# Reordering the start-up phase across the scalar, vector and tensor engines: WK transposes, first layer norm, xn transposes and WQ splits

A Trainium2 kernel in raw Bass, reviewed for correctness before it was run.

## The reference

~~~python
import numpy as np
import jax
import jax.numpy as jnp
def _softmax(x, axis=-1):
    return jax.nn.softmax(x, axis=axis)
def _gelu(x):
    return jax.nn.gelu(x, approximate=True)
def _silu(x):
    return jax.nn.silu(x)
def _sigmoid(x):
    return jax.nn.sigmoid(x)
def _layernorm(x, axis=-1, eps=1e-05):
    m = jnp.mean(x, axis=axis, keepdims=True)
    v = jnp.var(x, axis=axis, keepdims=True)
    return (x - m) / jnp.sqrt(v + eps)
def _scatter_add(tgt, idx, src, axis=0):
    return tgt.at[idx].add(src)
def _segment_sum(src, seg, n):
    return jax.ops.segment_sum(src, seg, n)
kernel_name = 'mk_perceiver_d1_seqx_r4_ac92ac'
def setup_inputs(seed: int=0):
    np.random.seed(seed)
    _w = jnp.asarray
    def _rec_inputs():
        import jax
        import jax.numpy as jnp
        _rk = jax.random.key(seed)
        x = -0.0002928 + 1 * jax.random.normal(jax.random.fold_in(_rk, 1), (8, 64, 256), jnp.float32)
        _lenS = 64 - jax.random.randint(jax.random.fold_in(_rk, 7), (8,), 0, max(1, 64 // 4) + 1, jnp.int32)
        _lenS2 = 1601 - jax.random.randint(jax.random.fold_in(_rk, 8), (8,), 0, max(1, 1601 // 4) + 1, jnp.int32)
        _ctx_1024P = jax.random.normal(jax.random.fold_in(_rk, 11), (8, 16, 256), jnp.float32)
        _ctx_1024c = jax.random.dirichlet(jax.random.fold_in(_rk, 511), 0.3 * jnp.ones((16,), jnp.float32), (8, 1601))
        _ctx_1024t = jnp.einsum('bsk,bkd->bsd', _ctx_1024c, _ctx_1024P)
        _ctx_1024t = _ctx_1024t * jax.lax.rsqrt(jnp.mean(jnp.square(_ctx_1024t)) + 1e-12) * 0.953939
        ctx_1024 = -1.39393e-06 + 0.999914 * (_ctx_1024t + 0.3 * jax.random.normal(jax.random.fold_in(_rk, 611), (8, 1601, 256), jnp.float32))
        return (x, ctx_1024)
    x, ctx_1024 = _rec_inputs()
    def _L0_xattn_setup():
        import jax, jax.numpy as jnp
        import numpy as np
        import math
        D_MODEL = 256
        HEADS = 16
        DK = 64
        DV = 64
        key = jax.random.key(seed)
        ks = jax.random.split(key, 8)
        N, QL, KL = (2, 512, 512)
        s = 1.0 / math.sqrt(D_MODEL)
        return {'Q': jax.random.normal(ks[0], (N, QL, D_MODEL), jnp.float32), 'K': jax.random.normal(ks[1], (N, KL, D_MODEL), jnp.float32), 'V': jax.random.normal(ks[2], (N, KL, D_MODEL), jnp.float32), 'WQ': jax.random.normal(ks[3], (D_MODEL, HEADS * DK), jnp.float32) * s, 'WK': jax.random.normal(ks[4], (D_MODEL, HEADS * DK), jnp.float32) * s, 'WV': jax.random.normal(ks[5], (D_MODEL, HEADS * DV), jnp.float32) * s, 'WO': jax.random.normal(ks[6], (HEADS * DV, D_MODEL), jnp.float32) * (1.0 / math.sqrt(HEADS * DV)), 'bO': jnp.zeros((D_MODEL,), jnp.float32)}
    _L0_xattn_all = _L0_xattn_setup()
    _L0_xattn_in = {k: v for k, v in _L0_xattn_all.items() if k in ('WQ', 'WK', 'WV', 'WO', 'bO')}
    del _L0_xattn_all
    def _L0_attn_setup():
        import jax, jax.numpy as jnp
        import numpy as np
        B, S, D = (2, 512, 256)
        H, P = (16, 64)
        NUM_OUT = 256
        key = jax.random.key(seed)
        ks = jax.random.split(key, 9)
        sc = 0.05
        return {'x': jax.random.normal(ks[0], (B, S, D), jnp.float32), 'q_w': jax.random.normal(ks[1], (H, P, D), jnp.float32) * sc, 'q_b': jax.random.normal(ks[2], (H, 1, P), jnp.float32) * sc, 'k_w': jax.random.normal(ks[3], (H, P, D), jnp.float32) * sc, 'k_b': jax.random.normal(ks[4], (H, 1, P), jnp.float32) * sc, 'v_w': jax.random.normal(ks[5], (H, P, D), jnp.float32) * sc, 'v_b': jax.random.normal(ks[6], (H, 1, P), jnp.float32) * sc, 'l_w': jax.random.normal(ks[7], (NUM_OUT, P * H), jnp.float32) * sc, 'l_b': jax.random.normal(ks[8], (1, NUM_OUT), jnp.float32) * sc}
    _L0_attn_all = _L0_attn_setup()
    _L0_attn_in = {k: v for k, v in _L0_attn_all.items() if k in ('q_w', 'q_b', 'k_w', 'k_b', 'v_w', 'v_b', 'l_w', 'l_b')}
    del _L0_attn_all
    def _L0_ffn_setup():
        import jax, jax.numpy as jnp
        import numpy as np
        DIM = 256
        HIDDEN = 768
        SCALE = 1.0 / 127.0
        def _dequant(w_int, dtype):
            return w_int.astype(dtype) * jnp.asarray(SCALE, dtype)
        key = jax.random.key(seed)
        k_x, k_g, k_u, k_d = jax.random.split(key, 4)
        x = jax.random.normal(k_x, (4, 512, DIM), dtype=jnp.float32)
        w_gate = jax.random.randint(k_g, (HIDDEN, DIM), -127, 128, dtype=jnp.int32)
        w_up = jax.random.randint(k_u, (HIDDEN, DIM), -127, 128, dtype=jnp.int32)
        w_down = jax.random.randint(k_d, (DIM, HIDDEN), -127, 128, dtype=jnp.int32)
        return {'x': x, 'w_gate': w_gate, 'w_up': w_up, 'w_down': w_down}
    _L0_ffn_all = _L0_ffn_setup()
    _L0_ffn_in = {k: v for k, v in _L0_ffn_all.items() if k in ('w_gate', 'w_up', 'w_down')}
    del _L0_ffn_all
    return {'x': x, 'ctx_1024': ctx_1024, 'L0_xattn_WQ': _L0_xattn_in['WQ'], 'L0_xattn_WK': _L0_xattn_in['WK'], 'L0_xattn_WV': _L0_xattn_in['WV'], 'L0_xattn_WO': _L0_xattn_in['WO'], 'L0_xattn_bO': _L0_xattn_in['bO'], 'L0_attn_q_w': _L0_attn_in['q_w'], 'L0_attn_q_b': _L0_attn_in['q_b'], 'L0_attn_k_w': _L0_attn_in['k_w'], 'L0_attn_k_b': _L0_attn_in['k_b'], 'L0_attn_v_w': _L0_attn_in['v_w'], 'L0_attn_v_b': _L0_attn_in['v_b'], 'L0_attn_l_w': _L0_attn_in['l_w'], 'L0_attn_l_b': _L0_attn_in['l_b'], 'L0_ffn_w_gate': _L0_ffn_in['w_gate'], 'L0_ffn_w_up': _L0_ffn_in['w_up'], 'L0_ffn_w_down': _L0_ffn_in['w_down']}
def reference(x, ctx_1024, L0_xattn_WQ, L0_xattn_WK, L0_xattn_WV, L0_xattn_WO, L0_xattn_bO, L0_attn_q_w, L0_attn_q_b, L0_attn_k_w, L0_attn_k_b, L0_attn_v_w, L0_attn_v_b, L0_attn_l_w, L0_attn_l_b, L0_ffn_w_gate, L0_ffn_w_up, L0_ffn_w_down):
    import jax
    import jax.numpy as jnp
    def _L0_xattn_ref(Q, K, V, WQ, WK, WV, WO, bO):
        import jax, jax.numpy as jnp
        import numpy as np
        import math
        D_MODEL = 256
        HEADS = 16
        DK = 64
        DV = 64
        N, ql, _ = Q.shape
        kl = K.shape[1]
        q = (Q @ WQ).reshape(N, ql, HEADS, DK)
        k = (K @ WK).reshape(N, kl, HEADS, DK)
        v = (V @ WV).reshape(N, kl, HEADS, DV)
        compat = jnp.einsum('nqhk,nlhk->nhql', q, k) / math.sqrt(DK)
        weights = jax.nn.softmax(compat, axis=3)
        attn = jnp.einsum('nhqk,nkhv->nqhv', weights, v).reshape(N, ql, HEADS * DV)
        return attn @ WO + bO
    def _L0_attn_ref(x, q_w, q_b, k_w, k_b, v_w, v_b, l_w, l_b):
        import jax, jax.numpy as jnp
        import numpy as np
        B, S, D = (2, 512, 256)
        H, P = (16, 64)
        NUM_OUT = 256
        q = jnp.einsum('bsd,hpd->bhsp', x, q_w) + q_b
        k = jnp.einsum('bsd,hpd->bhsp', x, k_w) + k_b
        v = jnp.einsum('bsd,hpd->bhsp', x, v_w) + v_b
        scores = jnp.einsum('bhqp,bhkp->bhqk', q, k) / jnp.sqrt(jnp.float32(P))
        attn = jax.nn.softmax(scores, axis=2)
        ctx = jnp.einsum('bhqk,bhkp->bqhp', attn, v)
        concat = ctx.reshape(ctx.shape[0], ctx.shape[1], H * P)
        out = concat @ l_w.T + l_b
        return out
    def _L0_ffn_ref(x, w_gate, w_up, w_down):
        import jax, jax.numpy as jnp
        import numpy as np
        DIM = 256
        HIDDEN = 768
        SCALE = 1.0 / 127.0
        def _dequant(w_int, dtype):
            return w_int.astype(dtype) * jnp.asarray(SCALE, dtype)
        wg = _dequant(w_gate, x.dtype)
        wu = _dequant(w_up, x.dtype)
        wd = _dequant(w_down, x.dtype)
        gate = jnp.einsum('bsd,hd->bsh', x, wg)
        up = jnp.einsum('bsd,hd->bsh', x, wu)
        h = jax.nn.silu(gate) * up
        return jnp.einsum('bsh,dh->bsd', h, wd)
    x = x + _L0_xattn_ref(_layernorm(x, axis=-1), ctx_1024, ctx_1024, L0_xattn_WQ, L0_xattn_WK, L0_xattn_WV, L0_xattn_WO, L0_xattn_bO)
    x = x + _L0_attn_ref(_layernorm(x, axis=-1), L0_attn_q_w, L0_attn_q_b, L0_attn_k_w, L0_attn_k_b, L0_attn_v_w, L0_attn_v_b, L0_attn_l_w, L0_attn_l_b)
    x = x + _L0_ffn_ref(_layernorm(x, axis=-1), L0_ffn_w_gate, L0_ffn_w_up, L0_ffn_w_down)
    return x
_drawn_inputs = setup_inputs
def setup_inputs(seed=0):
    import zlib
    import numpy as np
    out = dict(_drawn_inputs(seed))
    spreads = {'L0_xattn_bO': (0.0, 0.1)}
    factors = {}
    for name, (base, spread) in spreads.items():
        noise = np.random.default_rng([zlib.crc32(name.encode()), seed]).standard_normal(out[name].shape)
        drawn = base * np.exp(spread * noise) if base else spread * noise
        out[name] = jnp.asarray(drawn.astype(out[name].dtype))
    for name, factor in factors.items():
        out[name] = (out[name] * factor).astype(out[name].dtype)
    return out
~~~

## The kernel before

This version passed the check below.

Parts that the change does not touch are left out, as marked.

~~~python
from contextlib import ExitStack
import concourse.bass as bass
from concourse import mybir
F32 = mybir.dt.float32
F32R = mybir.dt.float32r
I32 = mybir.dt.int32
ALU = mybir.AluOpType
ACT = mybir.ActivationFunctionType
AX = mybir.AxisListType
P = 128
EPS = 1e-5
SBUF_START = 16512
def perceiver_layer(nc, x, ctx, WQ, WK, WV, WO, bO, q_w, q_b, k_w, k_b, v_w, v_b, l_w, l_b,
                    w_gate, w_up, w_down, out):
    NB, SQ, D = x.shape
    SL = ctx.shape[1]
    HD = WQ.shape[1]
    KD = D // P
    NT = HD // P
    DH = P // 2
    TOK = NB * SQ
    NI = TOK // P
    HT = TOK // 2
    G = NB * NT
    JF = SL // P
    JR = SL - JF * P
    NJ = JF + 1
    NC = 4
    CW = (SL - 1) // NC
    CL = (NC - 1) * CW
    SLP = NC * CW + 2
    HID = w_gate.shape[0]
    NM = HID // P
    SCALE = float(DH) ** -0.5
    assert NC * CW + 1 == SL and CW % 2 == 0 and SQ == DH and 0 < JR < P and NT == 8
    GROUPS = [(0, 4), (4, 8), (8, 12), (12, NJ)]
    CTG = [(0, 2), (2, 4), (4, 6), (6, 8), (8, 10), (10, 11), (11, 12), (12, NJ)]
    NG, NCT = len(GROUPS), len(CTG)
    RING = NT * NG + NCT
    CT_STEP = NT - 2
    CT_AT = (0, 1, 5, 8, 11)
    CT_EARLY = len(CT_AT)
    CT_NEED = [next(i for i, c in enumerate(CTG) if c[1] * P >= min((n + 1) * CW + 2 * (n == NC - 1), JF * P + 1)) + 1
               for n in range(NC)]
    place = [SBUF_START]
    def sb(name, shape, dt=F32, at=None):
# ... lines 47 to 53 left out
        return nc.alloc_sbuf_tensor_at(name, shape, dt, offset=at)
    ident = sb("ident", [P, P])
    xs = sb("xs", [P, NI, D])
    bo_row = sb("bo_row", [P, D])
# ... lines 58 to 79 left out
    WQs = sb("WQs", [P, KD, HD], at=heads_at)
    WKs = sb("WKs", [P, KD, HD], at=heads_at + 4 * KD * HD)
    WVs = sb("WVs", [P, KD, HD])
    WVs_end = place[0]
    wo_at = place[0]
    WKT = sb("WKT", [P, NT, D])
# ... lines 86 to 133 left out
    with ExitStack() as es:
        ps = es.enter_context(nc.psum_tensor("ps", [P, 8, 512], F32))
        SC, TP, ACC, MISC = 0, 4, 6, 7
        QB = [SC, SC + 1, SC + 2, SC + 3, SC, SC + 1, ACC, TP + 1]
        XT = [TP, SC, SC]
        HEAD_BANKS = [(2, 3, 0, 1), (4, 5, 6, 7), (0, 1, 6, 7), (2, 3, 4, 5)]
        SELF_BANK = [4, 6, 0, 2]
        Y_BANK = [[0, 1, 2, 3], [4, 5, 6, 7], [4, 5, 6, 7]]
        def sem(name):
            return es.enter_context(nc.semaphore(name))
        x_loaded, wv_loaded = [sem(f"x_loaded{i}") for i in range(NI)], sem("wv_loaded")
        wq_loaded, wk_loaded = ([sem(f"{w}_loaded{c}") for c in range(4)] for w in ("wq", "wk"))
        raw_loaded, rows_loaded, wo_loaded, nat_loaded, f_loaded = (
            sem("raw_loaded"), sem("rows_loaded"), sem("wo_loaded"), sem("nat_loaded"), sem("f_loaded"))
# ... lines 148 to 152 left out
        wq_hi, wq_ready = sem("wq_hi"), sem("wq_ready")
        wkT_filled, wkT_copied, q_filled, q_low, q_high = (
            sem("wkT_filled"), sem("wkT_copied"), sem("q_filled"), sem("q_low"), sem("q_high"))
        ring_filled, ring_hi, ring_freed = sem("ring_filled"), sem("ring_hi"), sem("ring_freed")
        scores_filled, row_max, neg_max, exp_done, sum_done, rinv_ready = (
# ... lines 158 to 174 left out
        WT_N = 16 + 9
        FFN_N = 2 * NM
        PROJ = [(kind, h, n) for h in range(2) for kind, count in (("v", 4), ("q", NT), ("k", NT)) for n in range(count)]
# ... lines 178 to 217 left out
        def _(sp):
# ... lines 219 to 222 left out
            for i in range(0, NI, 2):
                sp.dma_start(xs[:, i, :], x_tok[:, i, :]).then_inc(x_loaded[i], 16)
            for dst, w, loaded in ((WKs, WK, wk_loaded), (WQs, WQ, wq_loaded)):
                for c in range(4):
                    sp.dma_start(dst[:, :, c * D:(c + 1) * D], w.rearrange("(k p) n -> p k n", p=P)[:, :, c * D:(c + 1) * D]
# ... lines 228 to 257 left out
        def _(pool):
            pool.memset(ident[:], 0.0).then_inc(ident_zeroed, 1)
            pool.wait_ge(ident_zeroed, 1)
            pool.affine_select(out=ident[:], in_=ident[:], compare_op=ALU.not_equal, fill=1.0, base=0,
                               pattern=[[-1, P]], channel_multiplier=1).then_inc(ident_ready, 1)
            pool.memset(ctxT[:, :, :, SL:SLP].bitcast(F32), 0.0).then_inc(pads_zeroed, 1)
            for half in range(2):
                lo, hi = half * DH, half * DH + DH
                if half:
                    pool.wait_ge(qbd_zeroed, 1)
                else:
                    pool.wait_ge(pads_zeroed, 1)
                pool.memset(qbd[lo:hi, :, :, DH - lo:P - lo], 0.0).then_inc(qbd_zeroed, 1)
            def split(b):
                pool.wait_ge(raw_loaded, 32 * b + 32)
                if isinstance(b, int) and b == 0:
                    pool.wait_ge(qbd_zeroed, 2)
                else:
                    pool.wait_ge(ctx_ready, b)
                parts = ((0, JF, P), (JF, NJ, JR))
                for n, (j0, j1, rows) in enumerate(parts):
                    if n:
                        pool.wait_ge(ctx_hi, 2 * b + 1)
                    pool.tensor_copy(ctxs[0:rows, b % 2, j0:j1, 0, :], raw[0:rows, j0:j1, :]).then_inc(ctx_hi, 1)
                pool.wait_ge(ctx_hi, 2 * b + 2)
                for n, (j0, j1, rows) in enumerate(parts):
                    if n:
                        pool.wait_ge(ctx_lo, b + 1)
                    pool.tensor_tensor(ctxs[0:rows, b % 2, j0:j1, 1, :], raw[0:rows, j0:j1, :],
                                       ctxs[0:rows, b % 2, j0:j1, 0, :].bitcast(F32), ALU.subtract
                                       ).then_inc(ctx_ready if n else ctx_lo, 1)
            split(0)
            pool.wait_ge(q_filled, NT)
            split(1)
            with pool.Fori(2, NB) as b:
                pool.wait_ge(av_filled, NT * (b - 1))
                split(b)
            pool.wait_ge(wo_loaded, 16)
            pool.wait_ge(ring_filled, ct_base(NB - 1) + NCT)
            pool.wait_ge(av_filled, NT * (NB - 1))
            pool.tensor_copy(WOp[:, 0, :, :], WOs[:]).then_inc(wo_hi, 1)
            pool.wait_ge(wo_hi, 1)
            pool.tensor_tensor(WOp[:, 1, :, :], WOs[:], WOp[:, 0, :, :].bitcast(F32), ALU.subtract).then_inc(wo_ready, 1)
            for i in range(1, NI):
                pool.wait_ge(hp_hi, i + 1)
                if i == 1:
                    pool.wait_ge(hp_ready, 1)
                pool.tensor_tensor(headsP[1][:, :, i * P:(i + 1) * P], headsT[:, :, i * P:(i + 1) * P],
                                   headsP[0][:, :, i * P:(i + 1) * P].bitcast(F32), ALU.subtract).then_inc(hp_ready, 1)
            pool.wait_ge(y_filled, NI)
            for half in range(2):
                lo, hi = half * DH, half * DH + DH
                if half:
                    pool.wait_ge(q2_zeroed, 1)
                else:
                    pool.wait_ge(hp_ready, NI)
                pool.memset(q2[lo:hi, :, :, DH - lo:P - lo], 0.0).then_inc(q2_zeroed, 1)
            pool.wait_ge(q2_zeroed, 2)
            pool.wait_ge(f_loaded, 48)
            for n in range(3):
                pool.tensor_scalar(fnat[n], fint[n][:], 1.0 / 127.0, None, ALU.mult).then_inc(f_scaled, 1)
        @block.scalar
        def _(act):
            for i in range(1, NI, 2):
                act.dma_start(xs[:, i, :], x_tok[:, i, :]).then_inc(x_loaded[i], 16)
            def table(func, n):
                act.wait_ge(ident_ready, 1)
                act.activation(warm[:, n:n + 1], ident[:, 0:1], func)
            def ln_sqrt(n, i):
                act.wait_ge(ln_veps, NI * n + i + 1)
                act.activation(std[:, i:i + 1], veps[:, i:i + 1], ACT.Sqrt).then_inc(ln_std, 1)
            def xnT_split_hi(n, h):
                act.wait_ge(xnT_filled, 2 * n + h + 1)
                act.activation(xnT_half(0, h), xnT_bank(n, h), ACT.Copy).then_inc(xnT_hi, 1)
            def wkT_copy(c):
                act.wait_ge(wkT_filled, c + 1)
                act.activation(WKT[:, 2 * c:2 * c + 2, :].rearrange("p t d -> p (t d)"), ps[:, SC + c, :], ACT.Copy
                               ).then_inc(wkT_copied, 1)
            def wq_split_hi(c):
                act.wait_ge(wq_loaded[c], 16)
                act.activation(WQp[:, 0, :, c * D:(c + 1) * D], WQs[:, :, c * D:(c + 1) * D], ACT.Copy).then_inc(wq_hi, 1)
            table(ACT.Sqrt, 0)
            wkT_copy(0)
            wkT_copy(1)
            for i in range(NI):
                ln_sqrt(0, i)
            wkT_copy(2)
            wkT_copy(3)
            xnT_split_hi(0, 0)
            wq_split_hi(0)
            xnT_split_hi(0, 1)
            for c in range(1, 4):
                wq_split_hi(c)
            act.dma_start(bo_row[:], row(bO, D)).then_inc(rows_loaded, 16)
            act.dma_start(lb_row[:], row(l_b.rearrange("a n -> (a n)"), D)).then_inc(rows_loaded, 16)
            with nc.allow_non_contiguous_dma("one column per tile of two heads"):
                act.dma_start(qb_col[:], q_b.rearrange("(t h) a p -> (h a p) t", h=2)).then_inc(rows_loaded, 16)
                act.dma_start(kb_col[:], k_b.rearrange("(t h) a p -> (h a p) t", h=2)).then_inc(rows_loaded, 16)
            def q_copy(t):
                act.wait_ge(q_filled, t + 1)
                act.activation(qbd[0:DH, t, :, 0:DH], ps[0:DH, QB[t], :].rearrange("p (b q) -> p b q", q=SQ),
                               ACT.Copy).then_inc(q_low, 1)
            def ct_hi(b, i):
                j0, j1 = CTG[i]
                w = (j1 - j0) * P if j1 < NJ else JR
                act.wait_ge(ring_filled, ct_base(b) + i + 1)
                src = ps[:, ring_bank(i), :].rearrange("p (k n) -> p k n", k=KD)[:, :, 0:w]
                act.activation(ctxT[:, 0, :, j0 * P:j0 * P + w], src, ACT.Copy).then_inc(ring_hi, 1)
            def t_hi(b, t, i, last):
                j0, j1 = GROUPS[i]
                rows = P if j1 < NJ else JR
                act.wait_ge(ring_filled, t_base(b, t, last) + i + 1)
                act.activation(probsT[0:rows, 0, j0:j1, :].rearrange("p j n -> p (j n)"),
                               ps[0:rows, ring_bank(i), 0:(j1 - j0) * P], ACT.Copy).then_inc(ring_hi, 1)
            def qp_split_hi(g):
                act.wait_ge(qp_filled, g + 1)
                act.activation(qp[:, 0, :, :].rearrange("p k n -> p (k n)"), ps[:, MISC, 0:D], ACT.Copy
                               ).then_inc(qp_hi, 1)
            def exps(g, par):
                act.wait_ge(neg_max, g + 1)
                act.activation(probs[:, par, 0:CL].rearrange("p (c n) -> p c n", c=NC - 1), ps[:, SC:SC + NC - 1, 0:CW],
                               ACT.Exp, bias=negmax[:, par:par + 1], scale=SCALE, accum_out=expsum[:, par, 0:1])
                act.activation(probs[:, par, CL:SL], ps[:, SC + NC - 1, 0:SL - CL], ACT.Exp, bias=negmax[:, par:par + 1],
                               scale=SCALE, accum_out=expsum[:, par, 1:2]).then_inc(exp_done, 1)
            def o_scale_lo(g, par):
                act.wait_ge(av_filled, g + 1)
                act.wait_ge(rinv_ready, g + 1)
                act.wait_ge(o_ready, g)
                act.activation(o_lo[:], ps[:, ACC, D:2 * D], ACT.Copy, scale=rinv[:, par:par + 1]
                               ).then_inc(olo_ready, 1)
            def ot_copy(g):
                act.wait_ge(ot_filled, g + 1)
                act.activation(oT[:].rearrange("p k n -> p (k n)"), ps[:, MISC, 0:D], ACT.Copy).then_inc(ot_copied, 1)
            def heads_low(b, t, g):
                act.wait_ge(vp_filled, g + 1)
                act.activation(headsT[0:DH, t, bass.ds(b * SQ, SQ)], ps[0:DH, MISC, 0:DH], ACT.Copy).then_inc(vp_low, 1)
            act.wait_ge(qbd_zeroed, 2)
            for t in range(3):
                q_copy(t)
            for i in range(NCT):
                ct_hi(0, i)
                if i == 5:
                    qp_split_hi(0)
                if i % 2 and i < 6:
                    q_copy(i // 2 + 3)
            table(ACT.Exp, 1)
            qp_split_hi(1)
            exps(0, 0)
            for t in range(6, NT):
                q_copy(t)
            def step(b, t, first, last):
                g = b * NT + t
                before = not (first and t == 0)
                pb, pt = (b, t - 1) if t else (b - 1, NT - 1)
                ct = t == CT_STEP and not last
                spread = t == NT - 1 and not last
                if before:
                    o_scale_lo(g - 1, (t + 1) % 2)
                if spread:
                    for i in range(CT_EARLY, NCT):
                        ct_hi(b + 1, i)
                    ot_copy(g - 1)
                    t_hi(b, t, 0, last)
                    t_hi(b, t, 1, last)
                else:
                    t_hi(b, t, 0, last)
                    t_hi(b, t, 1, last)
                    if before:
                        ot_copy(g - 1)
                    t_hi(b, t, 2, last)
# ... lines 428 to 464 left out
            heads_split_hi(2)
            ln_sqrt(1, 0)
            heads_split_hi(3)
            wts(7)
            ln_sqrt(1, 1)
            wts(8, 9)
            xnT_split_hi(1, 0)
            wts(10)
            ln_sqrt(1, 2)
            wts(11)
            ln_sqrt(1, 3)
            xnT_split_hi(1, 1)
            table(ACT.Exp, 3)
            def soft_exp(i):
# ... lines 479 to 490 left out
                                   ACT.Identity, bias=qb_col[0:DH, t:t + 1]).then_inc(p_act, 1)
                if kind == "k":
                    act.activation(kT2[:, t, h * HT:(h + 1) * HT], ps[:, proj_bank(u), 0:HT], ACT.Identity,
                                   bias=kb_col[:, t:t + 1]).then_inc(p_act, 1)
                if wt_after(u) is not None:
                    wt_split_hi(wt_after(u))
            def heads2_hi(i):
                for c in range(4):
                    act.wait_ge(c_filled, 4 * i + c + 1)
                    for half in range(2):
                        dst, src = heads2_piece(i, c, half, 0)
                        ins = act.activation(dst, src, ACT.Copy)
                    ins.then_inc(c_hi, 1)
            heads2_hi(0)
            heads2_hi(1)
            soft_exp(2)
            soft_exp(3)
            table(ACT.Sqrt, 4)
            heads2_hi(2)
            ln_sqrt(2, 0)
            ln_sqrt(2, 1)
            heads2_hi(3)
            xnT_split_hi(2, 0)
            ln_sqrt(2, 2)
            ln_sqrt(2, 3)
            table(ACT.Sigmoid, 5)
            def sigmoids(u):
                act.wait_ge(g_filled, u + 1)
                if u >= 2:
                    act.wait_ge(g_silu, u - 1)
                act.activation(sg[:, u % 2, :], ps[:, proj_bank(u), 0:HT], ACT.Sigmoid).then_inc(g_sig, 1)
            def h_split_hi(u):
                act.wait_ge(h_full, u + 1)
                act.activation(hTp[:, 0, u % NM, (u // NM) * HT:(u // NM + 1) * HT], hf[:, u % 2, :], ACT.Copy
                               ).then_inc(h_hi, 1)
            sigmoids(0)
            xnT_split_hi(2, 1)
            for u in range(FFN_N):
                if u + 1 < FFN_N:
                    sigmoids(u + 1)
                h_split_hi(u)
        @block.vector
        def _(dve):
            def ln_first(n, i):
                m = NI * n + i + 1
                dve.wait_ge(x_ready, NI * (n - 1) + i + 1)
                dve.bn_stats(stats[:, i, :], xs[:, i, :]).then_inc(ln_stats, 1)
                dve.wait_ge(ln_stats, m)
                dve.bn_aggr(meanvar[:, i, :], stats[:, i, :]).then_inc(ln_mv, 1)
                dve.wait_ge(ln_mv, m)
                dve.tensor_scalar(veps[:, i:i + 1], meanvar[:, i, 1:2], EPS, None, ALU.add).then_inc(ln_veps, 1)
            def ln_last(n, i):
                m = NI * n + i + 1
                dve.wait_ge(ln_std, m)
                dve.reciprocal(rstd[:, i:i + 1], std[:, i:i + 1]).then_inc(ln_rstd, 1)
                dve.wait_ge(ln_rstd, m)
                dve.tensor_scalar(xn[:, i, :], xs[:, i, :], meanvar[:, i, 0:1], rstd[:, i:i + 1],
                                  ALU.subtract, ALU.mult).then_inc(ln_done, 1)
            def xnT_split_lo(n, h):
                dve.wait_ge(xnT_hi, 2 * n + h + 1)
                dve.tensor_tensor(xnT_half(1, h), xnT_bank(n, h), xnT_half(0, h).bitcast(F32),
                                  ALU.subtract).then_inc(xnT_ready, 1)
            for i in range(NI):
                dve.wait_ge(x_loaded[i], 16)
                dve.bn_stats(stats[:, i, :], xs[:, i, :]).then_inc(ln_stats, 1)
            for i in range(NI):
                dve.wait_ge(ln_stats, i + 1)
                dve.bn_aggr(meanvar[:, i, :], stats[:, i, :]).then_inc(ln_mv, 1)
            for i in range(NI):
                dve.wait_ge(ln_mv, i + 1)
                dve.tensor_scalar(veps[:, i:i + 1], meanvar[:, i, 1:2], EPS, None, ALU.add).then_inc(ln_veps, 1)
            for i in range(NI):
                dve.wait_ge(ln_std, i + 1)
                dve.reciprocal(rstd[:, i:i + 1], std[:, i:i + 1]).then_inc(ln_rstd, 1)
            for i in range(NI):
                dve.wait_ge(ln_rstd, i + 1)
                dve.tensor_scalar(xn[:, i, :], xs[:, i, :], meanvar[:, i, 0:1], rstd[:, i:i + 1],
                                  ALU.subtract, ALU.mult).then_inc(ln_done, 1)
            xnT_split_lo(0, 0)
            for c in range(4):
                dve.wait_ge(wq_hi, c + 1)
                dve.tensor_tensor(WQp[:, 1, :, c * D:(c + 1) * D], WQs[:, :, c * D:(c + 1) * D],
                                  WQp[:, 0, :, c * D:(c + 1) * D].bitcast(F32), ALU.subtract).then_inc(wq_ready, 1)
                if c == 0:
                    xnT_split_lo(0, 1)
            def q_copy(t):
                dve.wait_ge(q_filled, t + 1)
                dve.tensor_copy(qbd[DH:P, t, :, DH:P], ps[DH:P, QB[t], :].rearrange("p (b q) -> p b q", q=SQ)
                                ).then_inc(q_high, 1)
            def ct_lo(b, i):
                j0, j1 = CTG[i]
                w = (j1 - j0) * P if j1 < NJ else JR
                dve.wait_ge(ring_hi, ct_base(b) + i + 1)
                src = ps[:, ring_bank(i), :].rearrange("p (k n) -> p k n", k=KD)[:, :, 0:w]
                dve.tensor_tensor(ctxT[:, 1, :, j0 * P:j0 * P + w], src,
                                  ctxT[:, 0, :, j0 * P:j0 * P + w].bitcast(F32), ALU.subtract).then_inc(ring_freed, 1)
            def t_lo(b, t, i, last):
                j0, j1 = GROUPS[i]
                rows = P if j1 < NJ else JR
                dve.wait_ge(ring_hi, t_base(b, t, last) + i + 1)
                dve.tensor_tensor(probsT[0:rows, 1, j0:j1, :].rearrange("p j n -> p (j n)"),
                                  ps[0:rows, ring_bank(i), 0:(j1 - j0) * P],
                                  probsT[0:rows, 0, j0:j1, :].rearrange("p j n -> p (j n)").bitcast(F32),
                                  ALU.subtract).then_inc(ring_freed, 1)
            def qp_split_lo(g):
                dve.wait_ge(qp_hi, g + 1)
                dve.tensor_tensor(qp[:, 1, :, :].rearrange("p k n -> p (k n)"), ps[:, MISC, 0:D],
                                  qp[:, 0, :, :].rearrange("p k n -> p (k n)").bitcast(F32), ALU.subtract
                                  ).then_inc(qp_ready, 1)
            def max_first(g, par):
                dve.wait_ge(scores_filled, 2 * g + 1)
                dve.tensor_reduce(rowmax[:, par, 0:1], ps[:, SC:SC + NC - 1, 0:CW], AX.XY, ALU.max)
            def max_last(g, par):
                dve.wait_ge(scores_filled, 2 * g + 2)
                dve.tensor_reduce(rowmax[:, par, 1:2], ps[:, SC + NC - 1, 0:SL - CL], AX.X, ALU.max).then_inc(row_max, 1)
                dve.wait_ge(row_max, g + 1)
                dve.tensor_scalar(negmax[:, par:par + 1], rowmax[:, par, 0:1], rowmax[:, par, 1:2],
                                  -SCALE, ALU.max, ALU.mult).then_inc(neg_max, 1)
            def sums(g, par):
                dve.wait_ge(exp_done, g + 1)
                dve.tensor_tensor(rowsum[:, par:par + 1], expsum[:, par, 0:1], expsum[:, par, 1:2], ALU.add
                                  ).then_inc(sum_done, 1)
                dve.wait_ge(sum_done, g + 1)
                dve.reciprocal(rinv[:, par:par + 1], rowsum[:, par:par + 1]).then_inc(rinv_ready, 1)
            def o_finish(g, par):
                dve.wait_ge(rinv_ready, g + 1)
                dve.wait_ge(olo_ready, g + 1)
                dve.scalar_tensor_tensor(out=o_sb[:], in0=ps[:, ACC, 0:D], scalar=rinv[:, par:par + 1], in1=o_lo[:],
                                         op0=ALU.mult, op1=ALU.add).then_inc(o_ready, 1)
            def heads_high(b, t, g):
                dve.wait_ge(vp_filled, g + 1)
                dve.tensor_copy(headsT[DH:P, t, bass.ds(b * SQ, SQ)], ps[DH:P, MISC, DH:P]).then_inc(vp_high, 1)
            dve.wait_ge(qbd_zeroed, 2)
            for t in range(3):
                q_copy(t)
            for i in range(NCT):
                ct_lo(0, i)
                if i == 5:
                    qp_split_lo(0)
                if i % 2 and i < 6:
                    q_copy(i // 2 + 3)
            max_first(0, 0)
            max_last(0, 0)
            qp_split_lo(1)
            for t in range(6, NT):
                q_copy(t)
            sums(0, 0)
            def step(b, t, first, last):
                g = b * NT + t
                before = not (first and t == 0)
                pb, pt = (b, t - 1) if t else (b - 1, NT - 1)
                if last and t == 1:
                    dve.wait_ge(rows_loaded, 16 * 4)
                if last and 1 <= t <= NI:
                    dve.tensor_tensor(xs[:, t - 1, :], xs[:, t - 1, :], bo_row[:], ALU.add).then_inc(xb_ready, 1)
                if before:
                    o_finish(g - 1, (t + 1) % 2)
                ct = t == CT_STEP and not last
                spread = t == NT - 1 and not last
                more = not (last and t == NT - 1)
                par = (t + 1) % 2
                if spread:
                    for i in range(CT_EARLY, NCT):
                        ct_lo(b + 1, i)
# ... lines 655 to 711 left out
            add_y(0, 2)
            xnT_split_lo(1, 0)
            ln_first(1, 2)
            wts(10)
# ... lines 716 to 746 left out
            for u, (kind, h, n) in enumerate(PROJ):
                if kind == "v":
                    if h == 0 and n == 2:
                        xnT_split_lo(1, 1)
                    if h == 1 and n == 0:
                        soft_shift(0)
                        soft_shift(1)
                    i, c = 2 * h + n // 2, n % 2
                    dve.wait_ge(p_filled, u + 1)
                    dve.tensor_tensor(v2[:, i, c * 512:(c + 1) * 512], ps[:, proj_bank(u), :],
                                      vb_row[:, c * 512:(c + 1) * 512], ALU.add).then_inc(p_dve, 1)
                if kind == "q":
                    if h == 0 and n == 0:
                        dve.wait_ge(q2_zeroed, 2)
                    dve.wait_ge(p_filled, u + 1)
                    dve.tensor_scalar(q2[DH:P, n, 4 * h:4 * h + 4, DH:P],
                                      ps[DH:P, proj_bank(u), 0:HT].rearrange("p (b q) -> p b q", q=SQ),
                                      qb_col[DH:P, n:n + 1], None, ALU.add).then_inc(p_dve, 1)
                if kind == "k" and h == 0 and n % 2 == 0:
                    add_bias(1, lb_row, n // 2)
                if wt_after(u) is not None:
                    wt_split_lo(wt_after(u))
                if kind == "q" and h == 1 and n == 3:
                    soft_norm(0)
            soft_norm(1)
            heads2_lo(0)
            heads2_lo(1)
            dve.wait_ge(xb_ready, 2 * NI)
            soft_shift(2)
            soft_shift(3)
            soft_norm(2)
            soft_norm(3)
            add_y(1, 0)
            add_y(1, 1)
            heads2_lo(2)
            ln_first(2, 0)
            ln_first(2, 1)
            ln_last(2, 0)
            ln_last(2, 1)
            heads2_lo(3)
            xnT_split_lo(2, 0)
            for i in range(2, NI):
                add_y(1, i)
                ln_first(2, i)
            for i in range(2, NI):
                ln_last(2, i)
            def h_make(u):
                bank = proj_bank(u)
                dve.wait_ge(g_sig, u + 1)
                dve.tensor_tensor(gs[:, u % 2, :], ps[:, bank, 0:HT], sg[:, u % 2, :], ALU.mult).then_inc(g_silu, 1)
                dve.wait_ge(g_silu, u + 1)
                dve.tensor_tensor(hf[:, u % 2, :], ps[:, bank, HT:2 * HT], gs[:, u % 2, :], ALU.mult).then_inc(h_full, 1)
            def h_split_lo(u):
                m, h = u % NM, u // NM
                dve.wait_ge(h_hi, u + 1)
                dve.tensor_tensor(hTp[:, 1, m, h * HT:(h + 1) * HT], hf[:, u % 2, :],
                                  hTp[:, 0, m, h * HT:(h + 1) * HT].bitcast(F32), ALU.subtract).then_inc(h_ready, 1)
            h_make(0)
            xnT_split_lo(2, 1)
            for u in range(FFN_N):
                if 0 < u < FFN_N - 1:
                    h_make(u + 1)
                h_split_lo(u)
                if u == 0:
                    h_make(1)
                if u == NM:
                    add_y(2, 0)
                    add_y(2, 1)
            add_y(2, 2)
            add_y(2, 3)
        @block.tensor
        def _(pe):
            def product(out, n, left, right):
                for k in range(n):
                    for a, c in ((0, 0), (0, 1), (1, 0)):
                        ins = pe.matmul(out, left(a, k), right(c, k), start=(k == 0 and a + c == 0),
                                        stop=(k == n - 1 and a == 1))
                return ins
            def transpose_xn(n, i):
                pe.wait_ge(ln_done, NI * n + i + 1)
                for k in range(KD):
                    ins = pe.transpose(ps[:, XT[n] + i // 2, k * HT + (i % 2) * P:k * HT + (i % 2 + 1) * P],
                                       xn[:, i, k * P:(k + 1) * P], ident[:])
                if i % 2:
                    ins.then_inc(xnT_filled, 1)
            pe.wait_ge(ident_ready, 1)
            for t in range(NT):
                if t % 2 == 0:
                    pe.wait_ge(wk_loaded[t // 2], 16)
                for k in range(KD):
                    c = (t % 2) * D + k * P
                    ins = pe.transpose(ps[:, SC + t // 2, c:c + P], WKs[:, k, t * P:(t + 1) * P], ident[:])
                if t % 2:
                    ins.then_inc(wkT_filled, 1)
            for i in range(NI):
                transpose_xn(0, i)
            def project_q(t):
                if t < 4:
                    pe.wait_ge(wkT_copied, t + 1)
                elif t < 6:
                    pe.wait_ge(q_low, t - 3)
                    pe.wait_ge(q_high, t - 3)
                pe.wait_ge(wq_ready, t // 2 + 1)
                cols = [(h * HT, (h + 1) * HT) for h in range(2)] if t == 0 else [(0, TOK)]
                for h, (c0, c1) in enumerate(cols):
                    if t == 0:
                        pe.wait_ge(xnT_ready, h + 1)
                    ins = product(ps[:, QB[t], c0:c1], KD, lambda a, k: WQp[:, a, k, t * P:(t + 1) * P],
                                  lambda a, k: xnT[:, a, k, c0:c1])
                ins.then_inc(q_filled, 1)
            def ctx_transposes(b, i):
                j0, j1 = CTG[i]
                n = ct_base(b) + i
                if not (isinstance(b, int) and b == 0 and i < 2):
                    pe.wait_ge(ring_freed, n - 1)
                for k in range(KD):
                    for j in range(j0, j1):
                        r = P if j < JF else JR
                        c = k * 2 * P + (j - j0) * P
                        ins = pe.transpose(ps[:, ring_bank(i), c:c + r], raw[0:r, j, k * P:(k + 1) * P],
                                           ident[0:r, 0:r])
                ins.then_inc(ring_filled, 1)
            def probs_transposes(b, t, i, last):
                j0, j1 = GROUPS[i]
                pe.wait_ge(ring_freed, t_base(b, t, last) + i - 1)
                for j in range(j0, j1):
                    r = P if j < JF else JR
                    c = (j - j0) * P
                    ins = pe.transpose(ps[0:r, ring_bank(i), c:c + P], probs[:, t % 2, j * P:j * P + r], ident[:])
                ins.then_inc(ring_filled, 1)
            def q_by_wk(b, t, g):
                for k in range(KD):
                    ins = pe.matmul(ps[:, MISC, k * P:(k + 1) * P], WKT[:, t, k * P:(k + 1) * P], qbd[:, t, b, :],
                                    start=True, stop=True)
                ins.then_inc(qp_filled, 1)
            def scores_chunk(n):
                order = [(k, a, c) for k in range(KD) for a, c in ((0, 0), (0, 1), (1, 0))]
                w = CW if n < NC - 1 else CW + 2
                for r, (k, a, c) in enumerate(order):
                    ins = pe.matmul(ps[:, SC + n, 0:w], qp[:, a, k, :], ctxT[:, c, k, n * CW:n * CW + w],
                                    start=(r == 0), stop=(r == len(order) - 1))
                if n >= NC - 2:
                    ins.then_inc(scores_filled, 1)
            def o_transposes(g):
                pe.wait_ge(o_ready, g + 1)
                for k in range(KD):
                    ins = pe.transpose(ps[:, MISC, k * P:(k + 1) * P], o_sb[:, k * P:(k + 1) * P], ident[:])
                ins.then_inc(ot_filled, 1)
            def by_wv(t, g):
                pe.wait_ge(ot_copied, g + 1)
                for k in range(KD):
                    ins = pe.matmul(ps[:, MISC, 0:P], WVs[:, k, t * P:(t + 1) * P], oT[:, k, :],
                                    start=(k == 0), stop=(k == KD - 1))
                ins.then_inc(vp_filled, 1)
            for t in range(3):
                project_q(t)
            pe.wait_ge(raw_loaded, 32)
            for i in range(NCT):
                ctx_transposes(0, i)
                if i % 2 and i < 6:
                    project_q(i // 2 + 3)
                if i == 4:
                    pe.wait_ge(q_low, 1)
                    pe.wait_ge(q_high, 1)
                    q_by_wk(0, 0, 0)
            pe.wait_ge(pads_zeroed, 1)
            pe.wait_ge(qp_ready, 1)
            for n in range(NC):
                if n < 2:
                    pe.wait_ge(q_low, 5 + n)
                    pe.wait_ge(q_high, 5 + n)
                pe.wait_ge(ring_freed, CT_NEED[n])
                scores_chunk(n)
            q_by_wk(0, 1, 1)
            for t in range(6, NT):
                project_q(t)
# ... lines 923 to 984 left out
            def weight_transposes(n, pieces):
                if n >= 8:
                    pe.wait_ge(wt_ready, n - 3)
                for c, piece in enumerate(pieces):
                    ins = pe.transpose(ps[:, wt_bank(n), c * P:(c + 1) * P], piece, ident[:])
                ins.then_inc(wt_filled, 1)
            pe.wait_ge(nat_loaded, 48)
# ... lines 992 to 1162 left out
_INS = ['x', 'ctx_1024', 'L0_xattn_WQ', 'L0_xattn_WK', 'L0_xattn_WV', 'L0_xattn_WO', 'L0_xattn_bO',
        'L0_attn_q_w', 'L0_attn_q_b', 'L0_attn_k_w', 'L0_attn_k_b', 'L0_attn_v_w', 'L0_attn_v_b',
        'L0_attn_l_w', 'L0_attn_l_b', 'L0_ffn_w_gate', 'L0_ffn_w_up', 'L0_ffn_w_down']
_OUTS = [((8, 64, 256), 'float32')]
def kernel(**inputs):
# ... lines 1168 to 1173 left out
    for name in _INS:
        a = _np.ascontiguousarray(inputs[name])
        arrays[f"in_{name}_dram"] = a
        args.append(nc.dram_tensor(f"in_{name}_dram", a.shape, _mybir.dt.from_np(a.dtype), kind="ExternalInput").ap())
    for i, (shape, dtype) in enumerate(_OUTS):
        dt = _mybir.dt.from_np(_np.dtype(dtype))
        args.append(nc.dram_tensor(f"out_{i}_dram", shape, dt, kind="ExternalOutput").ap())
# ... lines 1181 to 1184 left out
~~~

## The change

The change shortens the path from the input loads to the first query projection. The tensor engine transposes the first two column chunks of WK, then the normalised x, and only then the other two chunks. The scalar engine takes the four layer-norm square roots first, splits both halves of the transposed x early, and copies the last two WK chunks later. The vector engine finishes both low halves of xnT before it starts on the WQ low parts.

~~~diff
--- before.py
+++ after.py
@@ -336,17 +336,17 @@
             def wq_split_hi(c):
                 act.wait_ge(wq_loaded[c], 16)
                 act.activation(WQp[:, 0, :, c * D:(c + 1) * D], WQs[:, :, c * D:(c + 1) * D], ACT.Copy).then_inc(wq_hi, 1)
             table(ACT.Sqrt, 0)
+            for i in range(NI):
+                ln_sqrt(0, i)
             wkT_copy(0)
             wkT_copy(1)
-            for i in range(NI):
-                ln_sqrt(0, i)
+            xnT_split_hi(0, 0)
+            xnT_split_hi(0, 1)
+            wq_split_hi(0)
             wkT_copy(2)
             wkT_copy(3)
-            xnT_split_hi(0, 0)
-            wq_split_hi(0)
-            xnT_split_hi(0, 1)
             for c in range(1, 4):
                 wq_split_hi(c)
             act.dma_start(bo_row[:], row(bO, D)).then_inc(rows_loaded, 16)
             act.dma_start(lb_row[:], row(l_b.rearrange("a n -> (a n)"), D)).then_inc(rows_loaded, 16)
@@ -566,14 +566,13 @@
                 dve.wait_ge(ln_rstd, i + 1)
                 dve.tensor_scalar(xn[:, i, :], xs[:, i, :], meanvar[:, i, 0:1], rstd[:, i:i + 1],
                                   ALU.subtract, ALU.mult).then_inc(ln_done, 1)
             xnT_split_lo(0, 0)
+            xnT_split_lo(0, 1)
             for c in range(4):
                 dve.wait_ge(wq_hi, c + 1)
                 dve.tensor_tensor(WQp[:, 1, :, c * D:(c + 1) * D], WQs[:, :, c * D:(c + 1) * D],
                                   WQp[:, 0, :, c * D:(c + 1) * D].bitcast(F32), ALU.subtract).then_inc(wq_ready, 1)
-                if c == 0:
-                    xnT_split_lo(0, 1)
             def q_copy(t):
                 dve.wait_ge(q_filled, t + 1)
                 dve.tensor_copy(qbd[DH:P, t, :, DH:P], ps[DH:P, QB[t], :].rearrange("p (b q) -> p b q", q=SQ)
                                 ).then_inc(q_high, 1)
@@ -829,18 +828,21 @@
                                        xn[:, i, k * P:(k + 1) * P], ident[:])
                 if i % 2:
                     ins.then_inc(xnT_filled, 1)
             pe.wait_ge(ident_ready, 1)
-            for t in range(NT):
-                if t % 2 == 0:
-                    pe.wait_ge(wk_loaded[t // 2], 16)
-                for k in range(KD):
-                    c = (t % 2) * D + k * P
-                    ins = pe.transpose(ps[:, SC + t // 2, c:c + P], WKs[:, k, t * P:(t + 1) * P], ident[:])
-                if t % 2:
-                    ins.then_inc(wkT_filled, 1)
+            def wk_transposes(c):
+                pe.wait_ge(wk_loaded[c], 16)
+                for t in range(2 * c, 2 * c + 2):
+                    for k in range(KD):
+                        col = (t % 2) * D + k * P
+                        ins = pe.transpose(ps[:, SC + c, col:col + P], WKs[:, k, t * P:(t + 1) * P], ident[:])
+                ins.then_inc(wkT_filled, 1)
+            wk_transposes(0)
+            wk_transposes(1)
             for i in range(NI):
                 transpose_xn(0, i)
+            wk_transposes(2)
+            wk_transposes(3)
             def project_q(t):
                 if t < 4:
                     pe.wait_ge(wkT_copied, t + 1)
                 elif t < 6:
~~~

## The check

The check is the build for the chip, then a run in the instruction-level simulator with its race detector on. The run must end, and the outputs must be finite and agree with the reference within bounds. The ways it can end:

A. it passes
B. a data race: two accesses to the same memory (SBUF, PSUM or DRAM) that nothing orders, a PSUM bank conflict among them
C. a semaphore race: a wait that different increments can meet, or an increment or clear that is not ordered with a wait and can change what the wait sees
D. deadlock or hang: instructions wait on each other for ever, whether the build finds the cycle, the simulator stops, or the run times out
E. NaN or inf turns up in an output or on the way
F. wrong values: finite, but they differ from the reference by more than the check allows
G. a read of memory that was never written or still holds another tile's data, or an access out of bounds
H. the build refuses the kernel: no space, an operand or instruction that the hardware rules do not allow, or a check of the builder such as low-precision accumulation
I. the chip stops the program with an error

## The review, before the run

The change moves instructions within three in-order queues. It adds no semaphore and removes no wait. The risks are a wait cycle, a PSUM bank reused too early, or an ordering that used to hold only through queue position.

**Wait cycles.** ACT now opens with `ln_sqrt(0, i)`. This waits on `ln_veps`, which DVE raises from `x_loaded` alone, with no PE work behind it. The odd x tiles are ACT's own DMAs, issued before these waits.

DVE then needs `ln_std` and raises `ln_done` to 4. PE runs `wk_transposes(0)` and `wk_transposes(1)` on `wk_loaded[0]` and `wk_loaded[1]`, then the xn transposes on `ln_done` 1 to 4. ACT's `wkT_copy(0)` and `wkT_copy(1)` need `wkT_filled` 1 and 2, both raised before the xn transposes.

`xnT_split_hi(0, 0)` and `xnT_split_hi(0, 1)` need `xnT_filled` 1 and 2. PE's last two WK chunks wait only for loads and target banks 2 and 3, which are still untouched. ACT's `wkT_copy(2)` and `wkT_copy(3)` follow from them. DVE's two `xnT_split_lo` calls need `xnT_hi` 1 and 2, which ACT raises before `wq_hi` 1. Each edge points forward, so there is no cycle.

**Counts.** `wk_transposes` increments once per call, on the last transpose of t = 2c+1, giving four increments as before. `wkT_copied` still rises in the order 0, 1, 2, 3, and `wq_hi` in the order 0 to 3. `xnT_filled`, `xnT_hi` and `xnT_ready` each reach 2. Every one of these semaphores has a single incrementing engine in this phase, so its waits are unambiguous.

**Banks 0 to 3.** `project_q(t)` writes bank t for t < 4 after `pe.wait_ge(wkT_copied, t + 1)`, and ACT copies bank c at exactly count c+1. This is the place that deserves the least trust. Formerly `xnT_ready` also implied that all four copies were done, because `xnT_split_hi` stood behind them on ACT. That implication is gone, but the explicit wait covers each bank: `project_q(2)` needs 3 and `project_q(3)` needs 4. For t = 4 and 5 the waits are on `q_low` and `q_high`, as before.

**Banks 4 and 5.** xn tiles 0 and 1 go to bank 4, tiles 2 and 3 to bank 5. ACT reads bank 4 only after PE has finished it, while PE may be writing bank 5 or banks 2 and 3. DVE reads bank 4 after `xnT_hi` 1 while ACT reads bank 5, and reads bank 5 after `xnT_hi` 2. No two engines share a bank unordered. The first two context transposes take no `ring_freed` wait, but PE has already waited for `xnT_ready` 2 in `project_q(0)`.

**WKT readers.** `q_by_wk(0, 0, 0)` runs at i == 4, after `project_q(3)` at i == 1 waited for `wkT_copied` 4. All of WKT is written by then.

**Shared SBUF.** WQs and WKs lie at `heads_at`, which by size looks like the headsT region. headsT is written only after `vp_filled`, long after PE's last WK transpose and after `wq_ready` 4 is required by `project_q(6)`. The layout lines are not shown. The Pool wait `pool.wait_ge(q_filled, NT)` before `split(1)` suggests that WQp or xnT share space with the second ctxs slot. That wait still follows every reader.

**Indices.** `col = (t % 2) * D + k * P` tops out at 384, so the write ends at 512, one full bank. Columns 256c to 256c+255 of WKs match the DMA chunk named by `wk_loaded[c]`.

**Numerics and tables.** The same operations run on the same data. Sqrt is warmed by `table(ACT.Sqrt, 0)` before the square roots, and the copies that follow do not depend on that order.

What remains is the unshown SP code and layout, which could rely on the old order. Nothing visible points to such a dependence.

Chances: A 94%, B 2.5%, C 0.5%, D 1.5%, E 0.2%, F 0.5%, G 0.4%, H 0.3%, I 0.1%.

Forecast: A

## The result

The version passed the check.

## Which parts matter

Each of these was run through the same check:

- the change without its part at lines 340 to 348 (from `wkT_copy(0)`) of the kernel before: passed the check
- the change without its part at lines 570 to 570 (from `for c in range(4):`) of the kernel before: deadlocked ("DeadlockException: Deadlock detected! / simulate(): machine quiescent with 41 timeline(s) still parked — deadlock: /   core 0 I-132: parked on SemWait { wait: SyncWait { sync_type: semaphore, id: 139, ant_name: Some("ring_filled"), wait_mode: sem_ge_imm, wait_value: Some(8), wait_reg: None }, receive_overhead_ns: 0 }")
- the change without its part at lines 833 to 843 (from `for t in range(NT):`) of the kernel before: passed the check

## Why

The change only reorders three in-order queues, so the questions are whether every wait still has its increment ahead of it and whether any bank or SBUF tile lost its guard. The runs with a part left out bear on the first question.

**The vector engine's second low half.** The change adds `xnT_split_lo(0, 1)` before the WQ loop and deletes the call under `if c == 0:` inside it. The run without the part at line 570 deadlocked. By its line range it lost the added call while the deletion stayed, so the call was nowhere. The other reading, with both edits undone, has no cycle: ACT raises `xnT_hi` 2 before it raises `wq_hi` 1.

With the call gone, `xnT_ready` stops at 1. In code order, PE meets `pe.wait_ge(xnT_ready, h + 1)` in `project_q(0)` with h == 1, which needs 2, before it can raise `q_filled` to 1. DVE's next increment of `xnT_ready` is `xnT_split_lo(1, 0)`, which stands after DVE's first `q_copy`, and that waits for `q_filled` 1. PE waits for DVE and DVE for PE.

The reported wait, `ring_filled` at 8, fits. PE's first context transposes come after `project_q(2)` and are never reached. The message does not name that waiter's engine, and the printed code does not settle it. In the full change the count is 2 and both halves pass.

**ACT against PE.** PE now runs the xn transposes between WK chunks 1 and 2. Those wait on `ln_done`, which DVE raises from ACT's `ln_std`. ACT runs all four `ln_sqrt(0, i)` before any WK copy, on `ln_veps`, which needs only the x loads and DVE. Then `wkT_filled` 1 and 2 and `xnT_filled` 1 and 2 are raised in the order in which ACT waits for them.

With the old ACT order kept, the run passed: there the square roots also precede `wkT_copy(2)`. With the old PE order kept, the run passed too: the WK transposes wait for loads only, so they cannot hold up the xn transposes for ever. With the vector engine's new order in place, neither reorder needs the other to pass this check.

A slip that would break it is ACT's `wkT_copy(2)` before the square roots. ACT would wait for `wkT_filled` 3, which PE raises only after the xn transposes; those need `ln_done`, and so `ln_std`, which stands behind `wkT_copy(2)` on ACT. This was not run.

**Banks 0 to 3.** Each holds a transposed WK chunk until ACT copies it, and then the q projection of the same index. `pe.wait_ge(wkT_copied, t + 1)` orders the copy before the overwrite for t < 4. The old ACT order also implied this through `xnT_ready`; that implication no longer covers chunks 2 and 3.

A second chain remains. `project_q(2)` and `project_q(3)` need `wq_ready` 2, hence `wq_hi` 2, and ACT issues `wq_split_hi(1)` after `wkT_copy(3)`. Whether the check would pass without the explicit wait was not run.

**WKT as an operand.** `q_by_wk(0, 0, 0)` follows `project_q(3)`, which waited for `wkT_copied` 4, so moving copies 2 and 3 later cannot expose an unwritten tile.

**Banks 4 and 5.** DVE reads bank 4 after `xnT_hi` 1 and bank 5 after `xnT_hi` 2, and ACT reads each after its `xnT_filled` count. Both DVE reads now come before the WQ lows, with the same waits.

**Not settled.** No timing is shown, so the runs do not say whether the start-up became shorter, or which reorder would carry a gain.

## On a chip

The pass says nothing about speed on a chip, and no timing is shown. The Trainium skill's PSUM page says that two engines on one bank and quadrant at once raise an error and mostly corrupt data; the code's semaphore waits order banks 0 to 5 in this phase, but no chip run is shown.

## The review in hindsight

The forecast was right. The wait-cycle trace decided it: it put the square roots first on ACT, showed that "`ln_veps`, which DVE raises from `x_loaded` alone" has no PE work behind it, and followed `ln_done`, `xnT_filled` and `xnT_hi` forward.

The count "`xnT_filled`, `xnT_hi` and `xnT_ready` each reach 2" proved to be the one that mattered most: the run that lost the moved call left `xnT_ready` at 1 and hung.

One omission is small. On banks 2 and 3 the review rested on the explicit `wkT_copied` wait alone and called that the least trusted place. It did not notice that `project_q(2)` also needs `wq_ready` 2, hence `wq_hi` 2, which comes from an ACT instruction placed after `wkT_copy(3)`. The conclusion stands either way.

The remarks on shared SBUF and on ring banks lean on layout lines that are left out. They rest on guesses about those lines; the passing run had the race detector on, but no run tests them one by one.

## What to carry to other kernels

When a call that increments a semaphore moves within a queue, count that semaphore again over the whole phase. Losing one such call left a PE wait one short here, and the run hung with a message about a semaphore further down the chain.

When a reorder spans several in-order queues, trace the waits of all the new orders together for a cycle; a mix of old and new queues tells whether the parts can be taken separately. Here old ACT with new PE, and old PE with new ACT, both passed, each with the vector engine's new order, so neither of the two reorders needs the other to pass this check.
